# A change to a kernel

A Trainium2 kernel in raw Bass for eight cores. Each change is traced through the code before it is run; then its result is given, and at the end why.

## The inputs

From the reference program:

~~~python
kernel_name = 'mk_sandwich_d1_jaxref_2048_f7ac39'
def setup_inputs(seed: int = 0):
    np.random.seed(seed)
    _w = jnp.asarray
    def _L0_attn_setup():
        import jax, jax.numpy as jnp
        import numpy as np
        D_MODEL = 2048
        NUM_HEADS = 16
        DILATION = 2
        SEG = 512
        HEAD_DIM = D_MODEL // NUM_HEADS
        def _dilated_attention(x):
            B, N, D = x.shape
            w, r, H, hd = (SEG, DILATION, NUM_HEADS, HEAD_DIM)
            pad = -N % w
            x = jnp.pad(x, ((0, 0), (0, pad), (0, 0)))
            Np = N + pad
            nseg = Np // w
            s = w // r
            xs = x.reshape(B, nseg, w, H, hd).transpose(0, 1, 3, 2, 4)
            offsets = jnp.arange(H) % r
            idx = offsets[:, None] + jnp.arange(s)[None, :] * r
            g = jnp.take_along_axis(xs, idx[None, None, :, :, None], axis=3)
            scale = jnp.asarray(hd, x.dtype) ** (-0.5)
            scores = jnp.einsum('bnhqd,bnhkd->bnhqk', g, g) * scale
            attn = jax.nn.softmax(scores, axis=-1)
            out = jnp.einsum('bnhqk,bnhkd->bnhqd', attn, g)
            out_full = jnp.zeros((B, nseg, H, w, hd), dtype=x.dtype)
            out_full = out_full.at[:, :, jnp.arange(H)[:, None], idx, :].set(out)
            out_full = out_full.transpose(0, 1, 3, 2, 4).reshape(B, Np, D)
            return out_full[:, :N, :]
        key = jax.random.key(seed)
        x = jax.random.normal(key, (4, 8192, D_MODEL), dtype=jnp.float32)
        return {'x': x}
    _L0_attn_in = _L0_attn_setup()
    def _L0_ffn_setup():
        import jax, jax.numpy as jnp
        import numpy as np
        TOP_K = 2
        key = jax.random.key(seed)
        ks = jax.random.split(key, 6)
        B, S, H, F, E = (1, 2048, 2048, 1408, 8)
        Fs = 2 * F
        std = jnp.float32(0.02)
        return {'hidden_states': jax.random.normal(ks[0], (B, S, H), jnp.float32), 'gate_weight': jax.random.normal(ks[1], (E, H), jnp.float32) * std, 'gate_up_weights': jax.random.normal(ks[2], (E, 2 * F, H), jnp.float32) * std, 'down_weights': jax.random.normal(ks[3], (E, H, F), jnp.float32) * std, 'shared_gate_up': jax.random.normal(ks[4], (2 * Fs, H), jnp.float32) * std, 'shared_down': jax.random.normal(ks[5], (H, Fs), jnp.float32) * std}
    _L0_ffn_in = _L0_ffn_setup()
    _d = {
        "L0_attn_x": _L0_attn_in["x"],
        "L0_ffn_gate_weight": _L0_ffn_in["gate_weight"],
        "L0_ffn_gate_up_weights": _L0_ffn_in["gate_up_weights"],
        "L0_ffn_down_weights": _L0_ffn_in["down_weights"],
        "L0_ffn_shared_gate_up": _L0_ffn_in["shared_gate_up"],
        "L0_ffn_shared_down": _L0_ffn_in["shared_down"],
    }
    _x0 = _d["L0_attn_x"]
    _d["L0_attn_x"] = jax.random.normal(jax.random.fold_in(jax.random.key(seed), 1), (16, 2048, 2048), dtype=_x0.dtype)
    del _x0
    return _d
~~~

## The kernel

This version passes the check below. Parts that the changes do not touch are left out, as marked.

~~~python
import numpy as np
import ml_dtypes
from contextlib import ExitStack
import concourse.bass as bass
import concourse.mybir as mybir
from concourse.bass_utils import run_bass_kernel_spmd
F32 = mybir.dt.float32
BF16 = mybir.dt.bfloat16
F16 = mybir.dt.float16
I32 = mybir.dt.int32
AF = mybir.ActivationFunctionType
ALU = mybir.AluOpType
AX = mybir.AxisListType
D = 2048
T = 4096
TB = 256
NG = T // TB
HC = 16
NHG = 8
F = 1408
NF = 11
NE = 8
NR = 2 * T // TB + NE - 1
NB = 2 * NG + NR
R0 = NG
S0 = NG + NR
EPS = 1e-5
SCL = 128.0 ** -0.5
OOB = float(1 << 20)
VP = 130
C_W8, C_KB, C_JB, C_PC = 0, 16, 32, 72
C_N = C_PC + NF
def build_program():
    nc = bass.Bass("TRN2", target_bir_lowering=False)
    x_in = nc.dram_tensor("x", [T, D], F32, kind="ExternalInput").ap()
    wgu_in = nc.dram_tensor("wgu_in", [NE * NF * 128, 4096], F32, kind="ExternalInput").ap()
    wdn_in = nc.dram_tensor("wdn_in", [NE * 4 * 128, NF * 512], F32, kind="ExternalInput").ap()
    sgu_in = nc.dram_tensor("sgu_in", [2 * NF * 128, 4096], F32, kind="ExternalInput").ap()
    sdn_in = nc.dram_tensor("sdn_in", [2 * 4 * 128, NF * 512], F32, kind="ExternalInput").ap()
    gate_in = nc.dram_tensor("gate_in", [128, HC * NE], F32, kind="ExternalInput").ap()
    cmat_in = nc.dram_tensor("cmat_in", [128, 384], BF16, kind="ExternalInput").ap()
    cst_in = nc.dram_tensor("cst_in", [128, C_N], F32, kind="ExternalInput").ap()
    tok_in = nc.dram_tensor("tok_in", [128, T // 128], F32, kind="ExternalInput").ap()
    iota_in = nc.dram_tensor("iota_in", [128, 256], BF16, kind="ExternalInput").ap()
    out = nc.dram_tensor("out", [T, D], F32, kind="ExternalOutput").ap()
    x1_d = nc.dram_tensor("x1_d", [T, D], BF16, kind="Internal").ap()
    xn2_d = nc.dram_tensor("xn2_d", [T, D], BF16, kind="Internal").ap()
    xt_d = nc.dram_tensor("xt_d", [NG * 128, HC * TB], BF16, kind="Internal").ap()
    ysh_d = nc.dram_tensor("ysh_d", [T, D], F32, kind="Internal").ap()
    wdn_d = nc.dram_tensor("wdn_d", [NE * 4 * 128, NF * 512], BF16, kind="Internal").ap()
    sgu_d = nc.dram_tensor("sgu_d", [NF * 128, 4096], BF16, kind="Internal").ap()
    sdn_d = nc.dram_tensor("sdn_d", [4 * 128, NF * 512], BF16, kind="Internal").ap()
    yr_d = nc.dram_tensor("yr_d", [NR * TB, D], F32, kind="Internal").ap()
    base = (nc.sbuf_base + 63) // 64 * 64
    place = [base]
    def sb(name, cols, dt, at=None):
        size = cols * (2 if dt in (BF16, F16) else 4)
        if at is None:
            at = place[0]
            place[0] = at + (size + 31) // 32 * 32
        return nc.alloc_sbuf_tensor_at(name, [128, cols], dt, offset=at), at
    wgu = [sb(f"wgu{i}", 4096, BF16)[0] for i in range(NF)]
    wdn = [sb(f"wdn{i}", NF * 512, BF16)[0] for i in range(4)]
    xT, _ = sb("xT", HC * TB, BF16)
    act, _ = sb("act", NF * TB, BF16)
    sil = [sb(f"sil{i}", TB, F32)[0] for i in range(2)]
    sga, sga_at = sb("sga", TB, F32)
    xn, slot0 = sb("xn", 2 * NHG * VP, BF16)
    xnT, xnT_at = sb("xnT", NHG * TB, BF16)
    xb, xb_at = [], []
    for i in range(2):
        a, at = sb(f"xb{i}", 2 * D, BF16)
        xb.append(a)
        xb_at.append(at)
    pex, pts = [], []
    for i in range(2):
# ... lines 77 to 83 left out
    for i in range(3):
        a, at = sb(f"ys{i}", 1024, F32)
        ys.append(a)
        if i == 0:
            slot1 = at
    xr, yat = [], []
    for i in range(2):
        a, at = sb(f"xr{i}", 2 * D, BF16)
        xr.append(a)
        yat.append(sb(f"yat{i}", D, F32, at)[0])
    fy, fr1, fr2, fx1 = [], [], [], []
    for i, at in enumerate((slot0, slot1)):
        fy.append(sb(f"fy{i}", D, F32, at)[0])
        fr1.append(sb(f"fra{i}", D, F32, at + 8192)[0])
        fx1.append(sb(f"fx{i}", D, BF16, at + 16384)[0])
        fr2.append(sb(f"frb{i}", D, F32, at + 20480)[0])
    wix, _ = sb("wix", NR * 15, I32, tab_at)
    tix, _ = sb("tix", NR * 2, I32, tab_at + 2368)
    tmpa, _ = sb("tmpa", NR * NE, F32, xb_at[0])
    tmpb, _ = sb("tmpb", NR * NE, F32, xb_at[0] + 1280)
    tmpc, _ = sb("tmpc", 64 * NE, F32, xb_at[0] + 2560)
    tmpd, _ = sb("tmpd", 80, F32, xb_at[0] + 4608)
    tmpe, _ = sb("tmpe", 80, F32, xb_at[0] + 7040)
    tbe, _ = sb("tbe", 12 * 40, F32, xb_at[0] + 5120)
    ohl = [sb(f"ohl{i}", 4 * 128, F16, xnT_at + 1024 * i)[0] for i in range(4)]
    ohh = [sb(f"ohh{i}", 4 * 256, F16, xb_at[1] + 2048 * i)[0] for i in range(4)]
    iot, _ = sb("iot", 256, BF16, slot0)
    lst, _ = sb("lst", 256, F16, slot0 + 512)
    sel, _ = sb("sel", 2 * 2 * NR, F16, slot0 + 1024)
    qix, _ = sb("qix", 64, I32, slot0 + 1344)
    lo, _ = sb("lo", 64, F32, slot0 + 1600)
    hi, _ = sb("hi", 64, F32, slot0 + 1856)
    cmat, _ = sb("cmat", 384, BF16)
    gts, _ = sb("gts", HC * NE, BF16)
    cst, _ = sb("cst", C_N, F32)
    tok, _ = sb("tok", T // 128, F32)
    st1, _ = sb("st1", 48, F32)
    st2, _ = sb("st2", 24, F32)
    ln1, _ = sb("ln1", 8, F32)
    ln2, _ = sb("ln2", 16, F32)
    ln3, _ = sb("ln3", 8, F32)
    nmx, _ = sb("nmx", 16, F32)
    lg, _ = sb("lg", 16, F32)
    ex, _ = sb("ex", 16, F32)
    ra, _ = sb("ra", 16, F32)
    rb, _ = sb("rb", 16, F32)
    rc, _ = sb("rc", 16, F32)
    m1, _ = sb("m1", 16, F32)
    m2, _ = sb("m2", 16, F32)
    msk, _ = sb("msk", 16, BF16)
    rsm, _ = sb("rsm", 16, F32)
    cnt, _ = sb("cnt", 8, F32)
    eid, _ = sb("eid", 64, F32)
    rnk, _ = sb("rnk", 64, F32)
    cmb, _ = sb("cmb", 64, F32)
    rpo, _ = sb("rpo", 64, I32, sga_at)
    assert place[0] <= nc.sbuf_usable_end, (place[0], nc.sbuf_usable_end)
    def apx(t, off, dims):
        return bass.AP(t, off, [[t.shape[1], 128]] + [list(d) for d in dims])
    def drm(t, off, dims):
        return bass.AP(t.tensor, off, [list(d) for d in dims])
    IDN = cmat[:, 0:128]
    UPP = cmat[:, 128:256]
    ONE = cmat[:, 256:384]
    with ExitStack() as ctx:
        En = ctx.enter_context
        ps = [En(nc.psum_tensor(f"ps{i}", [128, 512], F32)) for i in range(8)]
        pst = [p[:, :].bitcast(BF16).tensor for p in ps]
        GU = [0, 1]
        SB = [2, 3, 4]
        TPB = 5
        DN = [6, 7]
        def xbk(j):
            return [5, 2, 3, 4] if j < NG - 1 else [5, 4, 3, 4]
        def sem(n):
            return En(nc.semaphore(n))
        p_nt, p_sc, p_pt, p_av = sem("p_nt"), sem("p_sc"), sem("p_pt"), sem("p_av")
        p_gu, p_dn, p_xt, p_gate, p_rank = (sem("p_gu"), sem("p_dn"), sem("p_xt"),
                                            sem("p_gate"), sem("p_rank"))
        p_oh, p_tix = sem("p_oh"), sem("p_tix")
# ... lines 164 to 170 left out
        v_msk, v_rk, v_plc, v_wix, v_rpo = (sem("v_msk"), sem("v_rk"), sem("v_plc"),
                                            sem("v_wix"), sem("v_rpo"))
        v_oh, v_lst, v_tix = sem("v_oh"), sem("v_lst"), sem("v_tix")
        v_ya, v_ln4, v_out = sem("v_ya"), sem("v_ln4"), sem("v_out")
        d_cst, d_gts = sem("d_cst"), sem("d_gts")
        d_x = [sem(f"d_x{i}") for i in range(2)]
        d_w = [sem(f"d_w{i}") for i in range(15)]
        d_iot = sem("d_iot")
        d_xr = [sem(f"d_xr{i}") for i in range(2)]
        d_fra = [sem(f"d_fra{i}") for i in range(2)]
        d_frb = [sem(f"d_frb{i}") for i in range(2)]
        d_x1 = [sem(f"d_x1s{i}") for i in range(2)]
        d_xn2 = [sem(f"d_xn2s{i}") for i in range(2)]
        d_xts = sem("d_xts")
        d_wdb, d_shb = sem("d_wdb"), sem("d_shb")
        d_ys = [sem(f"d_ys{i}") for i in range(3)]
        d_fl = [sem(f"d_fl{i}") for i in range(2)]
        d_xtl, d_xtt = sem("d_xtl"), sem("d_xtt")
        d_out = [sem(f"d_out{i}") for i in range(2)]
        GU4 = [2, 3, 1, 0]
        DN4 = [4, 5, 6, 7]
        def gu_bank(n):
            return ps[GU[n % 2] if n < NF * S0 else GU4[(n - NF * S0) % 4]]
        def dn_bank(n):
            return ps[DN[n % 2] if n < 8 * S0 else DN4[(n - 8 * S0) % 4]]
        def w_loads(B):
            return 1 if B < R0 else (B - R0 + 2 if B < S0 else NR + 2)
        block = En(nc.Block(no_gpsimd_drain=True))
        @block.tensor
        def _(t):
            def attn_transposes(g, tt):
                t.wait_ge(v_xn, g + 1)
                bank = (TPB, SB[0])[tt]
                if g > 0:
                    t.wait_ge(a_xt, 4 * (g - 2) + 1 + tt if g >= 2 else 0)
                for h in range(NHG):
                    i = t.transpose(apx(pst[bank], h * 128, [[1, 128]]),
                                    apx(xn, tt * NHG * VP + h * VP, [[1, 128]]), IDN)
                i.then_inc(p_nt, 1)
# ... lines 210 to 223 left out
            def prob_transposes(k, h):
                t.wait_ge(a_exp, 8 * k + h + 1)
                if h >= 1:
                    t.wait_ge(a_pt, 8 * k + h)
                for kc in range(2):
                    for qc in range(2):
                        i = t.transpose(apx(pst[TPB], kc * 256 + qc * 128, [[1, 128]]),
                                        pex[h % 2][:, qc * 256 + kc * 128: qc * 256 + kc * 128 + 128],
                                        IDN)
                i.then_inc(p_pt, 1)
            def attn_out(k, h):
                t.wait_ge(a_pt, 8 * k + h + 1)
                if h < 2:
                    t.wait_ge(a_dn, max(0, 8 * (k - 2)))
                else:
                    t.wait_ge(v_av, 8 * k + h - 1)
                bank = ps[DN[h % 2]]
# ... lines 241 to 247 left out
            def gate_up(B, i):
                n = NF * B + i
                t.wait_ge(d_w[i], 16 * w_loads(B))
                if n < NF * S0:
                    t.wait_ge(v_act, max(0, n - 1))
                elif n >= NF * S0 + 2:
                    t.wait_ge(v_act, n - 3)
                if i == 0:
                    if B < R0:
                        t.wait_ge(a_xt, 4 * (B + 1))
                    elif B < S0:
                        t.wait_ge(d_xtt, 32 * (B - R0 + 1))
                    else:
                        t.wait_ge(d_xtl, 16 * (B - S0 + 1))
                bank = gu_bank(n)
                for part in range(2):
                    for hc in range(HC):
                        m = t.matmul(bank[:, part * 256:(part + 1) * 256],
                                     wgu[i][:, hc * 256 + part * 128: hc * 256 + part * 128 + 128],
                                     xT[:, hc * 256:(hc + 1) * 256],
                                     start=(hc == 0), stop=(hc == HC - 1))
                m.then_inc(p_gu, 1)
            def down(B, i):
                n = 8 * B + i
                tt, h4 = divmod(i, 4)
                t.wait_ge(d_w[NF + h4], 16 * w_loads(B))
                if 2 <= n < 8 * S0:
                    t.wait_ge(a_dn, n - 1)
                elif 8 * S0 + 2 <= n < 8 * S0 + 4:
                    t.wait_ge(a_dn, n - 3)
                elif n >= 8 * S0 + 4:
                    t.wait_ge(v_ya, n - 3 - 8 * S0)
                if B + 2 < NG and i < 2:
                    t.wait_ge(v_av, 8 * (B + 2) + 7 + i)
                if i == 0:
                    t.wait_ge(v_act, NF * B + NF - 1)
                bank = dn_bank(n)
                for fc in range(NF):
                    if i == 0 and fc == NF - 1:
                        t.wait_ge(v_act, NF * B + NF)
                    m = t.matmul(bank[:, :],
                                 act[:, fc * 256 + tt * 128: fc * 256 + tt * 128 + 128],
                                 wdn[h4][:, fc * 512:(fc + 1) * 512],
                                 start=(fc == 0), stop=(fc == NF - 1))
                m.then_inc(p_dn, 1)
            def block_transposes(j, b):
# ... lines 294 to 306 left out
                for h in range(8):
                    i = t.transpose(apx(pst[bank], h * 128, [[1, 128]]),
                                    xr[j % 2][:, tt * D + half * 1024 + h * 128:
                                              tt * D + half * 1024 + h * 128 + 128], IDN)
                i.then_inc(p_xt, 1)
            def gate(g):
                t.wait_ge(a_xt, 4 * (g + 1))
                for tt in range(2):
                    for hc in range(HC):
                        i = t.matmul(ps[SB[1]][:, tt * 8: tt * 8 + 8],
                                     xT[:, hc * 256 + tt * 128: hc * 256 + tt * 128 + 128],
                                     gts[:, hc * 8:(hc + 1) * 8],
                                     start=(hc == 0), stop=(hc == HC - 1))
                i.then_inc(p_gate, 1)
            def ranks(g):
                t.wait_ge(v_msk, g + 1)
                t.wait_ge(a_xt, 4 * (g + 1))
                bank = ps[SB[2]]
                t.matmul(bank[:, 0:8], UPP, msk[:, 0:8], start=True, stop=True)
                t.matmul(bank[:, 8:16], UPP, msk[:, 8:16], start=True, stop=False)
                t.matmul(bank[:, 8:16], ONE, msk[:, 0:8], start=False, stop=True)
                t.matmul(bank[:, 16:24], ONE, msk[:, 0:8], start=True, stop=False)
                i = t.matmul(bank[:, 16:24], ONE, msk[:, 8:16], start=False, stop=True)
                i.then_inc(p_rank, 1)
# ... lines 331 to 344 left out
            def tokens_of_blocks():
                t.wait_ge(v_lst, 2)
                for h in range(2):
                    i = t.matmul(ps[SB[0]][:, 256: 256 + 2 * NR], lst[:, h * 128:(h + 1) * 128],
                                 sel[:, h * 2 * NR:(h + 1) * 2 * NR], start=(h == 0), stop=(h == 1))
                i.then_inc(p_tix, 1)
# ... lines 351 to 354 left out
            for k in range(NB + 2):
                B = k - 2
# ... lines 357 to 385 left out
        def _(s):
            def silu_part(B, i):
                n = NF * B + i
                s.wait_ge(p_gu, n + 1)
                s.wait_ge(v_act, max(0, n - 1))
                src = gu_bank(n)[:, 0:256]
                if B < R0:
                    s.activation(sil[n % 2][:, :], src, AF.Tanh, scale=0.5).then_inc(a_sil, 1)
                else:
                    s.activation(sil[n % 2][:, :], src, AF.Silu).then_inc(a_sil, 1)
            def attn_evict(g, tt):
                bank = (TPB, SB[0])[tt]
                s.wait_ge(p_nt, 2 * g + tt + 1)
                s.activation(apx(xnT, tt * 128, [[256, 8], [1, 128]]),
                             apx(pst[bank], 0, [[128, 8], [1, 128]]), AF.Copy).then_inc(a_nt, 1)
            def prob_evict(k, h):
                s.wait_ge(p_pt, 8 * k + h + 1)
                s.wait_ge(p_av, max(0, 8 * k + h - 1))
                s.activation(pts[h % 2][:, :], apx(pst[TPB], 0, [[1, 512]]),
                             AF.Copy).then_inc(a_pt, 1)
            def exps(k, h):
                s.wait_ge(v_nm, 8 * k + h + 1)
                s.wait_ge(p_pt, max(0, 8 * k + h - 1))
                o = 4 * (h % 3)
                for qc in range(2):
                    i = s.activation(pex[h % 2][:, qc * 256:(qc + 1) * 256],
                                     ps[SB[h % 3]][:, qc * 256:(qc + 1) * 256], AF.Exp,
                                     bias=nmx[:, o + 2 + qc: o + 3 + qc], scale=SCL)
                i.then_inc(a_exp, 1)
            def down_evict(B, i):
                n = 8 * B + i
                q = n // 2
                s.wait_ge(p_dn, n + 1)
                s.wait_ge(d_ys[q % 3], 16 * (q // 3))
                s.activation(ys[q % 3][:, (i % 2) * 512: (i % 2) * 512 + 512],
                             ps[DN[n % 2]][:, :], AF.Copy).then_inc(a_dn, 1)
            def block_evict(j, b):
                tt, half = divmod(b, 2)
                s.wait_ge(p_xt, 4 * j + b + 1)
                if b == 0 and j >= 1:
                    s.wait_ge(d_xts, 16 * min(j, NG))
                    s.wait_ge(p_gate, min(j, NG))
                s.activation(apx(xT, half * 8 * 256 + tt * 128, [[256, 8], [1, 128]]),
                             apx(pst[xbk(j)[b]], 0, [[128, 8], [1, 128]]), AF.Copy).then_inc(a_xt, 1)
            def attn_norm(k):
                s.wait_ge(v_ln2, k + 1)
                for tt in range(2):
                    a = yat[k % 2][:, tt * 1024:(tt + 1) * 1024]
                    s.activation(a, a, AF.Identity, bias=ln2[:, 14 + tt: 15 + tt],
                                 scale=ln2[:, 12 + tt: 13 + tt]).then_inc(a_yn, 1)
            def route_exp(g):
                s.wait_ge(v_rd, g + 1)
                s.wait_ge(v_plc, g)
                s.activation(ex[:, :], ra[:, :], AF.Exp).then_inc(a_rex, 1)
            def residual(g, tt):
                n = 2 * g + tt
                s.wait_ge(v_ln4, n + 1)
                s.activation(fr1[tt][:, :], fx1[tt][:, :], AF.Identity,
                             bias=ln3[:, 6 + tt: 7 + tt]).then_inc(a_res, 1)
            attn_evict(0, 0)
            attn_evict(0, 1)
            for k in range(NB + 2):
                B = k - 2
                for i in range(NF):
                    if B >= 0 and i >= 1:
                        silu_part(B, i - 1)
                    if k < NG and 2 <= i < 10:
                        prob_evict(k, i - 2)
                    if k < NG and i < 8:
                        exps(k, i)
                    if 2 <= k < NG + 2 and i == (6 if k < NG + 1 else 1):
                        route_exp(k - 2)
                    if B >= S0 + 1 and i == 1:
                        residual(B - 1 - S0, 1)
                for i in range(8):
# ... lines 461 to 468 left out
                    if i >= 1 and 0 <= B < S0:
                        down_evict(B, i - 1)
                    if i == (4 if B >= 0 else 7) and k < NG:
                        attn_norm(k)
                if 0 <= B < S0:
# ... lines 474 to 476 left out
        def _(v):
            own = [0]
            def mark(i):
                i.then_inc(v_own, 1)
                own[0] += 1
            def settle():
                v.wait_ge(v_own, own[0])
# ... lines 484 to 497 left out
            def row_max(k, h):
                o = 4 * (h % 3)
                v.wait_ge(p_sc, 8 * k + h + 1)
                mark(v.tensor_reduce(nmx[:, o: o + 2],
                                     apx(ps[SB[h % 3]], 0, [[256, 2], [1, 256]]),
                                     axis=AX.X, op=ALU.max, negate=True))
                settle()
                v.tensor_scalar(nmx[:, o + 2: o + 4], nmx[:, o: o + 2], SCL, None,
                                op0=ALU.mult).then_inc(v_nm, 1)
# ... lines 507 to 521 left out
            def attn_evict(k, h):
                bank = ps[DN[h % 2]]
                v.wait_ge(p_av, 8 * k + h + 1)
                if h == 0 and k >= 2:
                    v.wait_ge(d_xn2[k % 2], 32 * (k // 2))
                    v.wait_ge(p_xt, 4 * (k - 1))
                mark(v.reciprocal(nmx[:, 12 + 2 * (h % 2): 14 + 2 * (h % 2)],
                                  apx(bank, 128, [[129, 2]])))
                settle()
                v.tensor_tensor(apx(yat[k % 2], h * 128, [[1024, 2], [1, 128]]),
                                apx(bank, 0, [[129, 2], [1, 128]]),
                                apx(nmx, 12 + 2 * (h % 2), [[1, 2], [0, 128]]),
                                op=ALU.mult).then_inc(v_av, 1)
            def ln1_stats(g, c):
                if c == 0:
                    v.wait_ge(d_x[g % 2], 32 * (g // 2 + 1))
                mark(v.bn_stats(st1[:, c * 6:(c + 1) * 6], xb[g % 2][:, c * 512:(c + 1) * 512]))
# ... lines 539 to 603 left out
            def two(buf):
                return apx(buf, 0, [[8, 2], [1, 8]])
            def per_tile(buf, o):
                return apx(buf, o, [[1, 2], [0, 8]])
            def logits(g):
                v.wait_ge(p_gate, g + 1)
                v.wait_ge(v_plc, g)
                v.tensor_copy(lg[:, :], ps[SB[1]][:, 0:16]).then_inc(v_lg, 1)
# ... lines 612 to 678 left out
            def split_ranks(g, n):
                def cols(buf):
                    return apx(buf, 2 * g, [[32, 2], [1, 2 * n]])
                v.wait_ge(v_plc, g + n)
                mark(v.tensor_scalar(cols(qix), cols(rnk), 1.0 / 128, -63.5 / 128,
                                     op0=ALU.mult, op1=ALU.add))
                settle()
                mark(v.scalar_tensor_tensor(cols(lo), cols(qix), -128.0, cols(rnk),
                                            op0=ALU.mult, op1=ALU.add))
                mark(v.scalar_tensor_tensor(cols(hi), cols(eid), 32.0, cols(qix),
                                            op0=ALU.mult, op1=ALU.add))
                settle()
            def one_hots(g):
                if g >= 4:
                    v.wait_ge(p_oh, g - 3)
                for u in range(4):
                    n = 32 * (u // 2) + 2 * g + u % 2
                    mark(v.tensor_scalar(ohl[g % 4][:, u * 128:(u + 1) * 128], iot[:, 0:128],
                                         lo[:, n: n + 1], tok[:, 2 * g + u % 2: 2 * g + u % 2 + 1],
                                         op0=ALU.is_equal, op1=ALU.mult))
                    i = v.tensor_scalar(ohh[g % 4][:, u * 256:(u + 1) * 256], iot[:, :],
                                        hi[:, n: n + 1], None, op0=ALU.is_equal)
                    if u < 3:
                        mark(i)
                settle()
                i.then_inc(v_oh, 1)
            def tb(n, w=NR):
                return tbe[:, n * 40: n * 40 + w]
            def blk(n):
                return apx(tbe, n * 40, [[1, NR], [0, NE]])
            def exv(n):
                return apx(tbe, n * 40, [[0, NR], [1, NE]])
            A3 = apx(tmpa, 0, [[NE, NR], [1, NE]])
            B3 = apx(tmpb, 0, [[NE, NR], [1, NE]])
            def blocks_table1():
# ... lines 714 to 721 left out
                for step in range(1, NE):
                    src = 0 if step == 1 else 1
                    mark(v.tensor_tensor(tbe[:, 40 + step: 41 + step], tbe[:, step: step + 1],
                                         tbe[:, src * 40 + step - 1: src * 40 + step], op=ALU.add))
                    settle()
                mark(v.tensor_copy(tbe[:, 40:41], tbe[:, 0:1]))
                settle()
                mark(v.tensor_tensor(tb(2, 8), tb(1, 8), tb(0, 8), op=ALU.subtract))
            def blocks_table2():
                mark(v.tensor_tensor(A3, apx(cst, C_JB, [[1, NR], [0, NE]]), exv(1), op=ALU.is_ge))
                settle()
                mark(v.tensor_reduce(tb(3), A3, axis=AX.X, op=ALU.add))
                settle()
                mark(v.memset(tbe[:, 4 * 40: 4 * 40 + 1], 0.0))
                mark(v.tensor_tensor(tbe[:, 4 * 40 + 1: 4 * 40 + NR], tbe[:, 3 * 40 + 1: 3 * 40 + NR],
                                     tbe[:, 3 * 40: 3 * 40 + NR - 1], op=ALU.is_equal))
                mark(v.tensor_tensor(A3, blk(3), apx(cst, C_JB, [[0, NR], [1, NE]]),
                                     op=ALU.is_equal))
                settle()
                mark(v.scalar_tensor_tensor(tb(5), tb(3), float(NE), tb(4),
                                            op0=ALU.is_ge, op1=ALU.max))
                mark(v.tensor_tensor(B3, A3, exv(2), op=ALU.mult))
                settle()
                mark(v.tensor_scalar(tb(5), tb(5), OOB, None, op0=ALU.mult))
                mark(v.tensor_reduce(tb(6), B3, axis=AX.X, op=ALU.add))
                settle()
# ... lines 748 to 752 left out
                mark(v.tensor_tensor(apx(wix, 0, [[15, NR], [1, NF]]),
                                     apx(tbe, 7 * 40, [[1, NR], [0, NF]]),
                                     apx(cst, C_PC, [[0, NR], [1, NF]]), op=ALU.add))
                i = v.tensor_tensor(apx(wix, NF, [[15, NR], [1, 4]]),
                                    apx(tbe, 8 * 40, [[1, NR], [0, 4]]),
                                    apx(cst, C_PC, [[0, NR], [1, 4]]), op=ALU.add)
                settle()
                i.then_inc(v_wix, 1)
            def blocks_table3():
# ... lines 762 to 764 left out
                mark(v.tensor_reduce(tb(10), B3, axis=AX.X, op=ALU.add))
                mark(v.tensor_scalar(tb(9), tb(9), float(TB), None, op0=ALU.mult))
                settle()
                mark(v.tensor_tensor(tb(10), tb(10), tb(9), op=ALU.subtract))
# ... lines 769 to 779 left out
                for h in range(2):
                    i = v.tensor_scalar(sel[:, h * 2 * NR:(h + 1) * 2 * NR], tmpd[:, 0: 2 * NR],
                                        cst[:, C_PC + h: C_PC + h + 1], None, op0=ALU.is_equal)
                    if h == 0:
                        mark(i)
                settle()
                i.then_inc(v_lst, 1)
            def lists_out():
                v.wait_ge(p_oh, NG)
                v.tensor_copy(lst[:, :], ps[SB[0]][:, 0:256]).then_inc(v_lst, 1)
            def tokens_out():
                v.wait_ge(p_tix, 1)
                v.scalar_tensor_tensor(tix[:, :], ps[SB[0]][:, 256: 256 + 2 * NR], float(T // 2),
                                       tmpe[:, 0: 2 * NR], op0=ALU.add,
                                       op1=ALU.add).then_inc(v_tix, 1)
            def rows_of_tokens():
                C3 = apx(tmpc, 0, [[NE, 64], [1, NE]])
                mark(v.tensor_tensor(C3, apx(eid, 0, [[1, 64], [0, NE]]),
                                     apx(cst, C_JB, [[0, 64], [1, NE]]), op=ALU.is_equal))
                settle()
                mark(v.tensor_tensor(C3, C3, apx(tbe, 2 * 40, [[0, 64], [1, NE]]), op=ALU.mult))
                settle()
                mark(v.tensor_reduce(tmpd[:, 0:64], C3, axis=AX.X, op=ALU.add))
                settle()
                v.scalar_tensor_tensor(rpo[:, :], tmpd[:, 0:64], float(TB), rnk[:, :],
                                       op0=ALU.mult, op1=ALU.add).then_inc(v_rpo, 1)
            def routed_sum(g, tt, c, q):
                n = 2 * g + tt
                if q == 0:
                    if c == 0:
                        v.wait_ge(d_fl[tt], 32 * (g + 1))
                    v.wait_ge((d_fra, d_frb)[c][tt], 16 * (g + 1))
                    settle()
                a = slice(q * 512, (q + 1) * 512)
                mark(v.scalar_tensor_tensor(fy[tt][:, a], (fr1, fr2)[c][tt][:, a],
                                            cmb[:, 32 * c + n: 32 * c + n + 1], fy[tt][:, a],
                                            op0=ALU.mult, op1=ALU.add))
            def shared_sum(B, i):
                tt, h4 = divmod(i, 4)
                n = 8 * B + i
                a = fy[tt][:, h4 * 512:(h4 + 1) * 512]
                settle()
                v.wait_ge(p_dn, n + 1)
                v.tensor_tensor(a, a, dn_bank(n)[:, :], op=ALU.add).then_inc(v_ya, 1)
                v.wait_ge(v_ya, n + 1 - 8 * S0)
                mark(v.bn_stats(st1[:, i * 6:(i + 1) * 6], a))
            def last_stats1(g, tt):
                settle()
                mark(v.bn_aggr(ln3[:, 2 * tt: 2 * tt + 2], st1[:, tt * 24:(tt + 1) * 24]))
                settle()
                mark(v.tensor_scalar(rsm[:, 12:13], ln3[:, 2 * tt + 1: 2 * tt + 2], EPS, None,
                                     op0=ALU.add))
                inv_sqrt(ln3[:, 4 + tt: 5 + tt], 1, 0, 1)
            def last_stats2(g, tt):
                inv_sqrt(ln3[:, 4 + tt: 5 + tt], 1, 1, 3)
                v.scalar_tensor_tensor(ln3[:, 6 + tt: 7 + tt], ln3[:, 2 * tt: 2 * tt + 1], -1.0,
                                       ln3[:, 4 + tt: 5 + tt], op0=ALU.mult,
                                       op1=ALU.mult).then_inc(v_ln4, 1)
            def last_sum(g, tt, q):
                if q == 0:
                    v.wait_ge(a_res, 2 * g + tt + 1)
                a = slice(q * 512, (q + 1) * 512)
                i = v.scalar_tensor_tensor(fr2[tt][:, a], fy[tt][:, a], ln3[:, 4 + tt: 5 + tt],
                                           fr1[tt][:, a], op0=ALU.mult, op1=ALU.add)
                if q < 3:
                    mark(i)
                else:
                    settle()
                    i.then_inc(v_out, 1)
# ... lines 849 to 854 left out
            for k in range(NB + 2):
                B = k - 2
# ... lines 857 to 933 left out
        def _(g):
            top_gu = g.to_reg(NE * NF * 128 - 1)
            top_dn = g.to_reg(NE * 4 * 128 - 1)
            top_tok = g.to_reg(T - 1)
            top_yr = g.to_reg(NR * TB - 1)
            def load_x(n):
                for tt in range(2):
                    g.dma_start(xb[n % 2][:, tt * D:(tt + 1) * D],
                                x_in[n * TB + tt * 128: n * TB + tt * 128 + 128, :]
                                ).then_inc(d_x[n % 2], 16)
            def load_first(i):
                if i < NF:
                    g.dma_start(wgu[i][:, :],
                                sgu_in[i * 128:(i + 1) * 128, :]).then_inc(d_w[i], 16)
                else:
                    o = (i - NF) * 128
                    g.dma_start(wdn[i - NF][:, :], sdn_in[o: o + 128, :]).then_inc(d_w[i], 16)
            def cast_down(n):
                g.dma_start(wdn_d[n * 128:(n + 1) * 128, :],
                            wdn_in[n * 128:(n + 1) * 128, :]).then_inc(d_wdb, 16)
            def cast_shared(i):
                if i < NF:
                    g.dma_start(sgu_d[i * 128:(i + 1) * 128, :],
                                sgu_in[(NF + i) * 128:(NF + i + 1) * 128, :]).then_inc(d_shb, 16)
                else:
                    o = (i - NF) * 128
                    g.dma_start(sdn_d[o: o + 128, :],
                                sdn_in[512 + o: 512 + o + 128, :]).then_inc(d_shb, 16)
            def load_second(i):
                if i < NF:
                    g.dma_start(wgu[i][:, :], sgu_d[i * 128:(i + 1) * 128, :]).then_inc(d_w[i], 16)
                else:
                    o = (i - NF) * 128
                    g.dma_start(wdn[i - NF][:, :], sdn_d[o: o + 128, :]).then_inc(d_w[i], 16)
            def slab_free(B, i):
                if i < NF:
                    g.wait_ge(p_gu, NF * B + i + 1)
                else:
                    g.wait_ge(p_dn, 8 * B + 4 + i - NF + 1)
            def load_routed(j, i):
                r = j - R0
                ix = bass.IndirectOffsetOnAxis(wix[:, r * 15 + i: r * 15 + i + 1], 0)
                if i < NF:
                    g.indirect_dma_start(wgu[i][:, :], None, wgu_in[:, :], ix,
                                         bounds_check=top_gu,
                                         oob_is_err=False).then_inc(d_w[i], 16)
                else:
                    g.indirect_dma_start(wdn[i - NF][:, :], None, wdn_d[:, :], ix,
                                         bounds_check=top_dn,
                                         oob_is_err=False).then_inc(d_w[i], 16)
            def fetch_rows(j):
                r = j - R0
                if r >= 2:
                    g.wait_ge(d_xtt, 32 * (r - 1))
                for tt in range(2):
                    g.indirect_dma_start(
                        xr[j % 2][:, tt * D:(tt + 1) * D], None, xn2_d[:, :],
                        bass.IndirectOffsetOnAxis(tix[:, 2 * r + tt: 2 * r + tt + 1], 0),
                        bounds_check=top_tok, oob_is_err=False).then_inc(d_xr[j % 2], 16)
            def fetch_results(n):
                tt = n % 2
                for c in range(2):
                    if n >= 2 and c == 0:
                        g.wait_ge(v_out, n - 1)
                    if n >= 2 and c == 1:
                        g.wait_ge(d_out[tt], 16 * (n // 2))
                    g.indirect_dma_start(
                        (fr1, fr2)[c][tt][:, :], None, yr_d[:, :],
                        bass.IndirectOffsetOnAxis(rpo[:, 32 * c + n: 32 * c + n + 1], 0),
                        bounds_check=top_yr, oob_is_err=False).then_inc((d_fra, d_frb)[c][tt], 16)
            load_x(0)
            g.dma_start(gts[:, :], gate_in[:, :]).then_inc(d_gts, 16)
            load_x(1)
            for k in range(NG - 2):
                for i in ((0, 1, 2, 3, 4, 5, 6), (7, 8, 9, 10, 11), (12, 13, 14))[k:k + 1]:
                    for n in i:
                        load_first(n)
                g.wait_ge(d_x1[k % 2], 32 * (k // 2 + 1))
                g.wait_ge(v_xn2, 2 * k + 2)
                load_x(k + 2)
                if k >= 2:
                    for n in range((k - 2) * 32 // 12, (k - 1) * 32 // 12):
                        cast_down(n)
            g.wait_ge(v_wix, 1)
            for j in range(R0, S0):
                for i in range(15):
                    if j == R0 and i == 3:
                        g.wait_ge(v_tix, 1)
                        g.wait_ge(p_xt, 4 * NG)
                        for p in range(2):
                            g.wait_ge(d_xn2[p], 32 * (NG // 2))
                        fetch_rows(j)
                    if i == (10 if j == R0 else 0) and j + 1 < S0:
                        fetch_rows(j + 1)
                    if i == NF and j == R0:
                        g.wait_ge(d_wdb, 16 * 4 * NE)
                    slab_free(j - 1, i)
                    load_routed(j, i)
                for i in {1: range(4), 2: range(4, 8), 5: range(8, 12),
                          6: range(12, 15)}.get(j - R0, ()):
                    cast_shared(i)
            g.wait_ge(d_shb, 16 * 15)
            for i in range(15):
                slab_free(S0 - 1, i)
                load_second(i)
            g.wait_ge(v_rpo, 1)
            n_half = 4 * S0
            for p in range(3):
                g.wait_ge(d_ys[p], 16 * len(range(p, n_half, 3)))
            for n in range(2 * NG):
                fetch_results(n)
        @block.sync
        def _(y):
            def store_half(B, q4):
                q = 4 * B + q4
                tt, half = divmod(q4, 2)
                y.wait_ge(a_dn, 8 * B + 2 * q4 + 2)
                if B < R0:
                    dst = drm(ysh_d, (B * TB + tt * 128) * D + half * 1024, [[D, 128], [1, 1024]])
                else:
                    dst = drm(yr_d, ((B - R0) * TB + tt * 128) * D + half * 1024,
                              [[D, 128], [1, 1024]])
                y.dma_start(dst, ys[q % 3][:, :]).then_inc(d_ys[q % 3], 16)
            def store_xt(g):
                y.wait_ge(a_xt, 4 * (g + 1))
                y.dma_start(xt_d[g * 128:(g + 1) * 128, :], xT[:, :]).then_inc(d_xts, 16)
            def store_rows(k, dst, src, done, landed):
                for tt in range(2):
                    y.wait_ge(done, 2 * k + tt + 1)
                    y.dma_start(dst[k * TB + tt * 128: k * TB + tt * 128 + 128, :],
                                src[:, tt * D:(tt + 1) * D]).then_inc(landed, 16)
            def transpose_rows(j):
                y.wait_ge(p_gu, NF * j)
                y.wait_ge(d_xr[j % 2], 32 * ((j - R0) // 2 + 1))
                for tt in range(2):
                    y.dma_start_transpose(apx(xT, tt * 128, [[256, HC], [1, 128]]),
                                          xr[j % 2][:, tt * D:(tt + 1) * D]).then_inc(d_xtt, 16)
            def load_last(n):
                tt = n % 2
                if n >= 2:
                    y.wait_ge(v_out, n - 1)
                y.dma_start(fy[tt][:, :], ysh_d[n * 128:(n + 1) * 128, :]).then_inc(d_fl[tt], 16)
                y.dma_start(fx1[tt][:, :], x1_d[n * 128:(n + 1) * 128, :]).then_inc(d_fl[tt], 16)
            def load_xt(g):
                y.wait_ge(p_gu, NF * (S0 + g))
                y.dma_start(xT[:, :], xt_d[g * 128:(g + 1) * 128, :]).then_inc(d_xtl, 16)
            def store_out(n):
                tt = n % 2
                y.wait_ge(v_out, n + 1)
                y.dma_start(out[n * 128:(n + 1) * 128, :], fr2[tt][:, :]).then_inc(d_out[tt], 16)
            y.dma_start(cmat[:, :], cmat_in[:, :]).then_inc(d_cst, 16)
            y.dma_start(cst[:, :], cst_in[:, :]).then_inc(d_cst, 16)
            y.dma_start(tok[:, :], tok_in[:, :]).then_inc(d_cst, 16)
            for k in range(S0 + 2):
                B = k - 2
                if B == S0 - 1:
                    load_xt(0)
                if R0 <= B + 1 < S0:
                    if B + 1 == R0:
                        y.wait_ge(d_xts, 16 * NG)
                    transpose_rows(B + 1)
                if B >= 0:
                    store_half(B, 0)
                    store_half(B, 1)
                if 1 <= k <= NG:
                    store_xt(k - 1)
                if k < NG:
                    store_rows(k, x1_d, xb[k % 2], v_x1, d_x1[k % 2])
                if B >= 0:
                    store_half(B, 2)
                if B >= 0 and k < S0 + 1:
                    store_half(B, 3)
                if k < NG:
                    store_rows(k, xn2_d, xr[k % 2], v_xn2, d_xn2[k % 2])
                if k == NG - 1:
                    y.wait_ge(d_x1[0], 32 * (NG // 2))
                    y.wait_ge(d_x1[1], 32 * (NG // 2))
                    y.wait_ge(v_av, 8 * NG)
                    y.dma_start(iot[:, :], iota_in[:, :]).then_inc(d_iot, 16)
            y.wait_ge(v_rpo, 1)
            y.wait_ge(d_x1[0], 32 * (NG // 2))
            y.wait_ge(d_x1[1], 32 * (NG // 2))
            n_half = 4 * R0
            y.wait_ge(d_ys[0], 16 * len(range(0, n_half, 3)))
            y.wait_ge(d_ys[1], 16 * len(range(1, n_half, 3)))
# ... lines 1119 to 1135 left out
    nc.finalize()
    return nc
def _columns():
    heads = list(range(0, 16, 2)) + list(range(1, 16, 2))
    return np.concatenate([np.arange(h * 128, (h + 1) * 128) for h in heads])
def _rows():
    seg = np.concatenate([np.arange(0, 512, 2), np.arange(1, 512, 2)])
    return np.concatenate([s * 512 + seg for s in range(T // 512)])
def _constants():
    cmat = np.zeros((128, 384), np.float32)
    cmat[:, 0:128] = np.eye(128)
    cmat[:, 128:256] = np.triu(np.ones((128, 128)), 1)
    cmat[:, 256:384] = 1.0
    p = np.arange(128)[:, None]
    cst = np.zeros((128, C_N), np.float32)
    cst[:, C_W8:C_W8 + 16] = np.tile(8 - np.arange(8), 2)
    cst[:, C_KB:C_KB + 16] = TB * np.arange(16)
    cst[:, C_JB:C_JB + NR] = np.arange(NR)
    cst[:, C_PC:C_PC + NF] = p + 128 * np.arange(NF)
    tok = (p + 128 * np.arange(T // 128) - T // 2).astype(np.float32)
    iota = np.tile(np.arange(256), (128, 1)).astype(ml_dtypes.bfloat16)
    return cmat.astype(ml_dtypes.bfloat16), cst, tok, iota
def _gate_up_slabs(w, cols):
    n = w.shape[0]
    w = w[:, :, cols].reshape(n, 2, NF, 128, HC, 128)
    return np.ascontiguousarray(w.transpose(0, 2, 5, 4, 1, 3)).reshape(n * NF * 128, 4096)
def _down_slabs(w, cols):
    n = w.shape[0]
    w = w[:, cols, :].reshape(n, 4, 512, NF, 128)
    return np.ascontiguousarray(w.transpose(0, 1, 4, 3, 2)).reshape(n * 4 * 128, NF * 512)
# ... lines 1166 to 1169 left out
    wgu = _gate_up_slabs(np.asarray(L0_ffn_gate_up_weights, dtype=np.float32), cols)
    wdn = _down_slabs(np.asarray(L0_ffn_down_weights, dtype=np.float32), cols)
# ... lines 1172 to 1195 left out
~~~

## The check

Each version is built for the chip and then run in the instruction-level simulator with its race detector on. The run must end, and the outputs must be finite and agree with the reference within bounds. A version can fail by a data race, a semaphore race, a deadlock, NaN or inf, wrong values, a read of memory that it has not written, or a refusal by the build. The simulator fills memory that was never written with NaN and refuses most reads of bytes that still belong to an earlier tile. The race detector takes semaphore waits and drains, with what follows from them, as order. Queue order serves between TensorE's matmuls and transposes, except in the row-tile case below; on another engine it does not order a compute instruction's write after an earlier compute instruction's read, whatever the distance. It also counts as data races, when nothing orders them, two engines on one PSUM bank and 32-partition quadrant, reads included; two matmuls from different row tiles of one tiling mode into one bank and quadrant; and two Pool instructions in which different Q7 cores both read or both write the same 16 partitions, the cores being counted from each operand's start partition. A wait on an engine's compute instruction covers its earlier compute instructions. Most reads of SBUF or PSUM bytes last written under another tensor's name are refused, padding included.

## Change 1, to the kernel above

~~~diff
--- before.py
+++ after.py
@@ -107,6 +107,7 @@
     tbe, _ = sb("tbe", 12 * 40, F32, xb_at[0] + 5120)
     ohl = [sb(f"ohl{i}", 4 * 128, F16, xnT_at + 1024 * i)[0] for i in range(4)]
     ohh = [sb(f"ohh{i}", 4 * 256, F16, xb_at[1] + 2048 * i)[0] for i in range(4)]
+    xTb, _ = sb("xTb", HC * TB, BF16, xb_at[1])
     iot, _ = sb("iot", 256, BF16, slot0)
     lst, _ = sb("lst", 256, F16, slot0 + 512)
     sel, _ = sb("sel", 2 * 2 * NR, F16, slot0 + 1024)
@@ -185,6 +186,7 @@
         d_wdb, d_shb = sem("d_wdb"), sem("d_shb")
         d_ys = [sem(f"d_ys{i}") for i in range(3)]
         d_fl = [sem(f"d_fl{i}") for i in range(2)]
+        d_fx = [sem(f"d_fx{i}") for i in range(2)]
         d_xtl, d_xtt = sem("d_xtl"), sem("d_xtt")
         d_out = [sem(f"d_out{i}") for i in range(2)]
         GU4 = [2, 3, 1, 0]
@@ -194,7 +196,9 @@
         def dn_bank(n):
             return ps[DN[n % 2] if n < 8 * S0 else DN4[(n - 8 * S0) % 4]]
         def w_loads(B):
-            return 1 if B < R0 else (B - R0 + 2 if B < S0 else NR + 2)
+            return 1 if B < R0 else (B - R0 + 3 if B < S0 else NR + 3)
+        def xt_of(B):
+            return xTb if R0 <= B < S0 and (B - R0) % 2 == 0 else xT
         block = En(nc.Block(no_gpsimd_drain=True))
         @block.tensor
         def _(t):
@@ -264,7 +268,7 @@
                     for hc in range(HC):
                         m = t.matmul(bank[:, part * 256:(part + 1) * 256],
                                      wgu[i][:, hc * 256 + part * 128: hc * 256 + part * 128 + 128],
-                                     xT[:, hc * 256:(hc + 1) * 256],
+                                     xt_of(B)[:, hc * 256:(hc + 1) * 256],
                                      start=(hc == 0), stop=(hc == HC - 1))
                 m.then_inc(p_gu, 1)
             def down(B, i):
@@ -440,6 +444,7 @@
             def residual(g, tt):
                 n = 2 * g + tt
                 s.wait_ge(v_ln4, n + 1)
+                s.wait_ge(d_fx[tt], 16 * (g + 1))
                 s.activation(fr1[tt][:, :], fx1[tt][:, :], AF.Identity,
                              bias=ln3[:, 6 + tt: 7 + tt]).then_inc(a_res, 1)
             attn_evict(0, 0)
@@ -732,7 +737,8 @@
                 settle()
                 mark(v.tensor_reduce(tb(3), A3, axis=AX.X, op=ALU.add))
                 settle()
-                mark(v.memset(tbe[:, 4 * 40: 4 * 40 + 1], 0.0))
+                mark(v.tensor_scalar(tbe[:, 4 * 40: 4 * 40 + 1], tbe[:, 3 * 40: 3 * 40 + 1], 0.0,
+                                     None, op0=ALU.is_equal))
                 mark(v.tensor_tensor(tbe[:, 4 * 40 + 1: 4 * 40 + NR], tbe[:, 3 * 40 + 1: 3 * 40 + NR],
                                      tbe[:, 3 * 40: 3 * 40 + NR - 1], op=ALU.is_equal))
                 mark(v.tensor_tensor(A3, blk(3), apx(cst, C_JB, [[0, NR], [1, NE]]),
@@ -807,7 +813,7 @@
                 n = 2 * g + tt
                 if q == 0:
                     if c == 0:
-                        v.wait_ge(d_fl[tt], 32 * (g + 1))
+                        v.wait_ge(d_fl[tt], 16 * (g + 1))
                     v.wait_ge((d_fra, d_frb)[c][tt], 16 * (g + 1))
                     settle()
                 a = slice(q * 512, (q + 1) * 512)
@@ -960,7 +966,10 @@
                     g.dma_start(sdn_d[o: o + 128, :],
                                 sdn_in[512 + o: 512 + o + 128, :]).then_inc(d_shb, 16)
             def load_second(i):
-                if i < NF:
+                if i < 5:
+                    g.dma_start(wgu[i][:, :],
+                                sgu_in[(NF + i) * 128:(NF + i + 1) * 128, :]).then_inc(d_w[i], 16)
+                elif i < NF:
                     g.dma_start(wgu[i][:, :], sgu_d[i * 128:(i + 1) * 128, :]).then_inc(d_w[i], 16)
                 else:
                     o = (i - NF) * 128
@@ -970,6 +979,12 @@
                     g.wait_ge(p_gu, NF * B + i + 1)
                 else:
                     g.wait_ge(p_dn, 8 * B + 4 + i - NF + 1)
+            def load_zero(i):
+                if i < NF:
+                    g.dma_start(wgu[i][:, :], wgu_in[i * 128:(i + 1) * 128, :]).then_inc(d_w[i], 16)
+                else:
+                    o = (i - NF) * 128
+                    g.dma_start(wdn[i - NF][:, :], wdn_d[o: o + 128, :]).then_inc(d_w[i], 16)
             def load_routed(j, i):
                 r = j - R0
                 ix = bass.IndirectOffsetOnAxis(wix[:, r * 15 + i: r * 15 + i + 1], 0)
@@ -1012,28 +1027,38 @@
                 g.wait_ge(v_xn2, 2 * k + 2)
                 load_x(k + 2)
                 if k >= 2:
-                    for n in range((k - 2) * 32 // 12, (k - 1) * 32 // 12):
-                        cast_down(n)
+                    for n in range(3 * (k - 2), 3 * (k - 1)):
+                        if n < 4 * NE:
+                            cast_down(n)
+                        else:
+                            cast_shared(NF + n - 4 * NE)
+            for i in range(15):
+                if i == 8:
+                    g.wait_ge(v_tix, 1)
+                    g.wait_ge(p_xt, 4 * NG)
+                    for p in range(2):
+                        g.wait_ge(d_xn2[p], 32 * (NG // 2))
+                    fetch_rows(R0)
+                if i == NF:
+                    g.wait_ge(d_wdb, 16 * 4 * NE)
+                slab_free(R0 - 1, i)
+                load_zero(i)
+            fetch_rows(R0 + 1)
             g.wait_ge(v_wix, 1)
-            for j in range(R0, S0):
+            for i in range(15):
+                g.wait_ge(d_w[i], 16 * 2)
+                load_routed(R0, i)
+            for j in range(R0 + 1, S0):
+                if j + 1 < S0:
+                    fetch_rows(j + 1)
                 for i in range(15):
-                    if j == R0 and i == 3:
-                        g.wait_ge(v_tix, 1)
-                        g.wait_ge(p_xt, 4 * NG)
-                        for p in range(2):
-                            g.wait_ge(d_xn2[p], 32 * (NG // 2))
-                        fetch_rows(j)
-                    if i == (10 if j == R0 else 0) and j + 1 < S0:
-                        fetch_rows(j + 1)
-                    if i == NF and j == R0:
-                        g.wait_ge(d_wdb, 16 * 4 * NE)
                     slab_free(j - 1, i)
                     load_routed(j, i)
-                for i in {1: range(4), 2: range(4, 8), 5: range(8, 12),
-                          6: range(12, 15)}.get(j - R0, ()):
+                for i in {1: (5, 6, 7), 2: (8, 9, 10)}.get(j - R0, ()):
                     cast_shared(i)
-            g.wait_ge(d_shb, 16 * 15)
             for i in range(15):
+                if i == 5:
+                    g.wait_ge(d_shb, 16 * 10)
                 slab_free(S0 - 1, i)
                 load_second(i)
             g.wait_ge(v_rpo, 1)
@@ -1063,17 +1088,20 @@
                     y.dma_start(dst[k * TB + tt * 128: k * TB + tt * 128 + 128, :],
                                 src[:, tt * D:(tt + 1) * D]).then_inc(landed, 16)
             def transpose_rows(j):
-                y.wait_ge(p_gu, NF * j)
+                if j == R0 + 1:
+                    y.wait_ge(d_xts, 16 * NG)
+                if j > R0:
+                    y.wait_ge(p_gu, NF * (j - 1))
                 y.wait_ge(d_xr[j % 2], 32 * ((j - R0) // 2 + 1))
                 for tt in range(2):
-                    y.dma_start_transpose(apx(xT, tt * 128, [[256, HC], [1, 128]]),
+                    y.dma_start_transpose(apx(xt_of(j), tt * 128, [[256, HC], [1, 128]]),
                                           xr[j % 2][:, tt * D:(tt + 1) * D]).then_inc(d_xtt, 16)
             def load_last(n):
                 tt = n % 2
                 if n >= 2:
                     y.wait_ge(v_out, n - 1)
                 y.dma_start(fy[tt][:, :], ysh_d[n * 128:(n + 1) * 128, :]).then_inc(d_fl[tt], 16)
-                y.dma_start(fx1[tt][:, :], x1_d[n * 128:(n + 1) * 128, :]).then_inc(d_fl[tt], 16)
+                y.dma_start(fx1[tt][:, :], x1_d[n * 128:(n + 1) * 128, :]).then_inc(d_fx[tt], 16)
             def load_xt(g):
                 y.wait_ge(p_gu, NF * (S0 + g))
                 y.dma_start(xT[:, :], xt_d[g * 128:(g + 1) * 128, :]).then_inc(d_xtl, 16)
@@ -1088,10 +1116,10 @@
                 B = k - 2
                 if B == S0 - 1:
                     load_xt(0)
-                if R0 <= B + 1 < S0:
-                    if B + 1 == R0:
-                        y.wait_ge(d_xts, 16 * NG)
-                    transpose_rows(B + 1)
+                if B == R0 - 1:
+                    transpose_rows(R0)
+                if R0 <= B < S0 - 2:
+                    transpose_rows(B + 2)
                 if B >= 0:
                     store_half(B, 0)
                     store_half(B, 1)
@@ -1103,6 +1131,8 @@
                     store_half(B, 2)
                 if B >= 0 and k < S0 + 1:
                     store_half(B, 3)
+                if B == R0 - 1:
+                    transpose_rows(R0 + 1)
                 if k < NG:
                     store_rows(k, xn2_d, xr[k % 2], v_xn2, d_xn2[k % 2])
                 if k == NG - 1:
~~~

### Trace

1. The diff, in order.
- `xTb` is a new 8192-byte name at `xb_at[1]`.
- `d_fx` is a new semaphore pair.
- `w_loads` rises by one for routed and last blocks. `xt_of` picks `xTb` for even routed blocks, and `gate_up` reads `xt_of(B)`.
- `residual` waits on `d_fx`; `routed_sum` waits `d_fl` at 16 per round.
- `tbe` row 4 column 0 becomes `is_equal` of row 3 column 0 with 0.
- `load_second` takes slabs 0 to 4 from `sgu_in`.
- `load_zero` is new: expert 0's slabs are loaded without an index.
- The Pool sequence is reordered: casts, `load_zero`, `fetch_rows(R0)`, `fetch_rows(R0 + 1)`, then routed loads.
- `transpose_rows` now waits `p_gu` at `NF * (j - 1)` and is issued one block earlier.

2. Constants: NG = 16, NR = 39, R0 = 16, S0 = 55. Even routed blocks are 16, 18, ..., 54.

3. Does `xTb` land on live bytes? `xn` takes 4160 bytes and `xnT` 4096, so `xb0` starts at slot0+8256 and `xb1` at slot0+16448. `xTb` covers slot0+16448 to 24640, which holds `xb[1]`, all four `ohh`, and parts of `fx1[0]` (16384 to 20480) and `fr2[0]` (20480 to 28672). The first write is `transpose_rows(16)`, behind `d_xr[0] >= 32`, behind `fetch_rows(R0)`, behind `v_tix`, behind `p_tix`, behind `v_lst >= 2`. `lists_out` waits `p_oh` at NG, so the one-hot matmuls are over. Sync itself waits both `d_x1` at k = 15. The early side is ordered.

4. The late side: block 54 reads `xTb`. `fetch_results` comes after `slab_free(54, i)`, which waits `p_gu` at 11*54+11. The printed calls do not show `load_last`; it belongs to left-out lines after the loop. The loop's last `store_half(54, 2)` waits `a_dn >= 438`, which follows block 54's gate-up on TensorE. Nothing printed conflicts there.

5. Are `xTb` and `xT` whole when read? Two transposes with `[[256, HC], [1, 128]]` at offsets 0 and 128 cover all 4096 columns under the right name. Reuse: block 18 writes `xTb` after `p_gu >= 11*17`, so gate-up of 16 and 17 is done. Block 17 writes `xT` after `p_gu >= 176` and `d_xts >= 256`. `load_xt(0)` waits `p_gu >= 605`. Buffer reuse closes.

6. Weight counts: `load_first` gives 16, `load_zero` 32, block 16's routed load 48. `w_loads(16)` = 3, `w_loads(54)` = 41, `w_loads(55)` = 42. `load_routed(R0, i)` follows `g.wait_ge(d_w[i], 16 * 2)`, so the two loads into one slab are ordered. Block 0 of expert 0 gets the skip mark through `is_equal`; the bytes loaded by `load_zero` (rows i*128 and o) are expert 0's. If block 0 belongs to another expert, the column is 0 and the real load runs.

7. Casts: k = 2 to 13 gives n = 0 to 35, so 32 down casts and `cast_shared(11..14)`. With 5 to 10 later that makes ten, matching `16 * 10`. Slabs 0 to 4 no longer need `sgu_d`. `d_fl` and `d_fx` each gain 16 per `load_last`, and each re-issue is held by `v_out`. `residual` waits `d_fx` before reading `fx1`. These agree.

8. Deadlock? `load_zero(0..7)` needs block 15's gate-up only, then `v_tix`. `fetch_rows(R0 + 1)` waits for nothing of routed blocks. `transpose_rows(17)` stands after `store_half(15, 3)`, and its fetch needs `p_dn` at 128, which block 15 supplies. No cycle appears in the printed lines.

9. Now `d_xtt`. Every transpose adds to this one semaphore: `.then_inc(d_xtt, 16)`, twice a block. Readers are `t.wait_ge(d_xtt, 32 * (B - R0 + 1))` and `g.wait_ge(d_xtt, 32 * (r - 1))`. Before the change, `y.wait_ge(p_gu, NF * j)` needed gate-up of block j-1, which had waited for the full count of j-1's transposes. Hence at most one block's pair was in flight.

10. Can two pairs be in flight after it? For block 16 the pair is issued at k = 17. Next come four stores waiting `a_dn` up to 128, all about block 15. Then `transpose_rows(17)` waits `d_xts >= 256`, `p_gu >= 176` (block 15), and `d_xr[1] >= 32`. The fetch for r = 1 skips its `d_xtt` wait since `r >= 2` is false. None of these waits follows the completion of block 16's pair, it seems.

11. TensorE for block 16 waits `d_xtt >= 32`. With both pairs outstanding, the four DMAs can add 64, and 32 may be reached by one half of block 16 plus one half of block 17, or by mixed engine increments. The Trainium skill's DMA page states that completion is not FIFO per issuing engine, and that two DMAs in flight on one semaphore let a wait pass before the first has landed. Sharing the sync queue therefore does not close it.

12. A middle trip: block 30, r = 14. It waits `p_gu >= 11*29`, so gate-up 28 is done, which needed `d_xtt >= 32*13`, through r = 12. Its fetch waited `32 * 13` as well. These two counts on `d_xtt` do not include block 29's pair (r = 13). For the last pair, 53 and 54, the counts are alike. The Pool wait likely has the same flaw: `fetch_rows(18)` waits 32 while pairs 16 and 17 may both be counting, and then overwrites `xr[0]`, which pair 16 reads.

13. Does anything else in the code order them? The other per-slot streams (`d_x`, `d_xr`, `d_x1`, `d_xn2`, `d_ys`) are split by slot; `d_xtt` stays single. Left-out tensor lines cannot help, because sync issues the second pair on the printed waits alone.

14. Weighing: buffers, weight counts, casts and the replaced `memset` hold. The fault is structural: increments of block 17 are likely not ordered with TensorE's wait for block 16 on `d_xtt`, whatever the timing. Stale reads by gate-up and an early overwrite of `xr` are consequences of the same ambiguous count. The forecast is that a semaphore race on `d_xtt` is reported first, at the first two routed blocks.

Verdict before the run: it fails with a semaphore race (chance of passing: 9 in 100).

### Result

The version failed with a semaphore race.

~~~text
SemaphoreRace: Pool (I-51514) waits for semaphore $182 d_xtt >= 64, which can be met by SP (I-53197) (incremented it to 48), SP (I-53198) (incremented it to 64) and also by SP (I-53198) (incremented it to 64), SP (I-53201) (incremented it to 80): on hardware the wait may pass after either.
~~~

## Trying a fix

Steps 9 to 12 found it. The Pool wait at 64 is `fetch_rows(19)` with `r = 3`: increments to 48 and 64 are block 17's pair, and 80 is block 18's first. A repair needs one count per buffer parity, for both waits, keeping the early transposes.

~~~diff
--- before.py
+++ after.py
@@ -188,5 +188,6 @@
         d_fl = [sem(f"d_fl{i}") for i in range(2)]
         d_fx = [sem(f"d_fx{i}") for i in range(2)]
-        d_xtl, d_xtt = sem("d_xtl"), sem("d_xtt")
+        d_xtl = sem("d_xtl")
+        d_xtt = [sem(f"d_xtt{i}") for i in range(2)]
         d_out = [sem(f"d_out{i}") for i in range(2)]
         GU4 = [2, 3, 1, 0]
@@ -261,5 +262,5 @@
                         t.wait_ge(a_xt, 4 * (B + 1))
                     elif B < S0:
-                        t.wait_ge(d_xtt, 32 * (B - R0 + 1))
+                        t.wait_ge(d_xtt[B % 2], 32 * ((B - R0) // 2 + 1))
                     else:
                         t.wait_ge(d_xtl, 16 * (B - S0 + 1))
@@ -1000,5 +1001,5 @@
                 r = j - R0
                 if r >= 2:
-                    g.wait_ge(d_xtt, 32 * (r - 1))
+                    g.wait_ge(d_xtt[j % 2], 32 * (r // 2))
                 for tt in range(2):
                     g.indirect_dma_start(
@@ -1096,5 +1097,6 @@
                 for tt in range(2):
                     y.dma_start_transpose(apx(xt_of(j), tt * 128, [[256, HC], [1, 128]]),
-                                          xr[j % 2][:, tt * D:(tt + 1) * D]).then_inc(d_xtt, 16)
+                                          xr[j % 2][:, tt * D:(tt + 1) * D]
+                                          ).then_inc(d_xtt[j % 2], 16)
             def load_last(n):
                 tt = n % 2
~~~

Pair j+2 is issued after `p_gu` shows block j's gate-up and after `d_xr` shows `fetch_rows(j+2)`. Both follow the waits for pair j, so each count has one meaning. The targets are `32 * ((B - R0) // 2 + 1)` and `32 * (r // 2)`. One more semaphore is used. The remaining risks are a use of `d_xtt` in left-out lines and a fault hidden behind this one; the printed buffer waits appear closed. Chance of passing: 80 in 100.

The patched version passed the check.

The run confirms that one count per parity removes the reported race, and that no other fault shows in this check; the patched version was not run on a chip. The patch cures the fault: pairs 17 and 18 may still be in flight together, each on its own semaphore, so the early transposes and both buffers stay. It gives up nothing of the change, and no other printed place needs mending.

## Why change 1 failed

The rule comes from the DMA page of the Trainium skill: a count that different DMAs' increments can meet does not show which of them landed. Among DMAs' increments, one that a wait does not count is safe only when it is ordered after the wait or after the increments that the wait counts. Here the increment to 80 has neither order: `transpose_rows(18)` waits `p_gu` at 187, which shows blocks 0 to 16, and the rows of `fetch_rows(18)`, which itself waited `d_xtt` only at 32. So the Pool wait at 64 may pass while a transpose of block 17 still reads `xr[1]`, which `fetch_rows(19)` then overwrites. In the kernel before the change, `y.wait_ge(p_gu, NF * j)` protected the single semaphore, since gate-up of block j-1 had waited for its own full count.

A chip could be harmed: the same page reports stale data when two in-flight DMAs share a semaphore.

The trace in hindsight. The verdict was right. Steps 9 and 12 decided it, and step 12 names, for block 18 where the report is for block 19, the Pool wait's early overwrite of `xr`.

Step 1 is false for block 16 in "`transpose_rows` now waits `p_gu` at `NF * (j - 1)` and is issued one block earlier": `transpose_rows(R0)` has no `p_gu` wait and keeps its place at `B == R0 - 1`.

Step 5 is false: "so gate-up of 16 and 17 is done". 11*17 = 187 covers blocks 0 to 16; block 17 is not done. `xTb` stays safe because, of the two, only block 16 reads it.

Step 14 is false in "reported first, at the first two routed blocks": the reported wait is `d_xtt >= 64`, and it concerns blocks 17 and 18.

Step 13's "Left-out tensor lines cannot help" looks in the wrong place for pair 16 and 17: the `a_dn` wait at 128 follows ScalarE's `down_evict(15, 6)`, which had waited `d_ys[0]` at 336, the full count of `store_half(15, 0)`, and sync issued that store behind block 16's pair. No run shows that pair racing.

Step 4 rested on left-out `load_last` calls. The patched version leaves the buffers, weight counts and casts alone and passes.

To carry over. When a wait is moved a block earlier so that two DMA pairs can be in flight, check whether they still share a completion semaphore on which a wait counts only some of them, and count which block the new wait value really proves finished.
